# A change to a kernel

A Trainium2 kernel in raw Bass. Each change is traced through the code before it is run; then its result is given, and at the end why.

## The inputs

The reference program's inputs, by name, type and shape:

~~~text
x: float32 [64, 128, 256]
adj: int32 [64, 128, 128]
L0_gnn_ln1_g: float32 [256]
L0_gnn_ln1_b: float32 [256]
L0_gnn_ln2_g: float32 [256]
L0_gnn_ln2_b: float32 [256]
L0_gnn_wq: float32 [256, 256]
L0_gnn_bq: float32 [256]
L0_gnn_wk: float32 [256, 256]
L0_gnn_bk: float32 [256]
L0_gnn_wv: float32 [256, 256]
L0_gnn_bv: float32 [256]
L0_gnn_wo: float32 [256, 256]
L0_gnn_bo: float32 [256]
L0_gnn_w1: float32 [256, 1024]
L0_gnn_b1: float32 [1024]
L0_gnn_w2: float32 [1024, 256]
L0_gnn_b2: float32 [256]
L1_gnn_Wq: float32 [256, 256]
L1_gnn_Wk: float32 [256, 256]
L1_gnn_Wv: float32 [256, 256]
L1_gnn_Wo: float32 [256, 256]
L1_gnn_bo: float32 [256]
L1_gnn_gamma: float32 [256]
L1_gnn_beta: float32 [256]
~~~

## The kernel

This version passes the check below. Parts that the changes do not touch are left out, as marked.

~~~python
import concourse.bass as bass
from concourse import mybir
from contextlib import ExitStack
GRAPHS, NODES, D = 64, 128, 256
HEADS = 8
HD = D // HEADS
HIDDEN = 4 * D
PER = 4
GROUPS = GRAPHS // PER + 1
TOK = PER * NODES
KT = D // 128
HT = HIDDEN // 128
# ... lines 13 to 21 left out
def size(g):
    return 2 if isinstance(g, int) and g in (0, GROUPS - 1) else PER
# ... lines 24 to 27 left out
def pair0(g):
    return 0 if isinstance(g, int) and g == 0 else 2 * g - 1
def ln0(g):
    return 0 if isinstance(g, int) and g == 0 else 13 * g - 6
def ln_end(g):
    return ln0(g) + 3 * size(g) + 1
def is_last(g):
    return isinstance(g, int) and g == GROUPS - 1
def toks(g):
    return slice(0, NODES * size(g))
def of_pair(q):
    return slice(2 * q, 2 * q + 2)
def build(nc, x, adj, ln1_g, ln1_b, ln2_g, ln2_b, wq, bq, wk, bk, wv, bv, wo, bo, w1, b1, w2, b2,
# ... lines 41 to 43 left out
    def group_of(t, inner, g):
        if isinstance(g, int) and g == 0:
            return t[0:2].rearrange(f"b {inner} -> n b {inner[-1]}")
        if isinstance(g, int) and g == GROUPS - 1:
            return t[GRAPHS - 2:GRAPHS].rearrange(f"b {inner} -> n b {inner[-1]}")
        return t[2:GRAPHS - 2].rearrange(f"(g b) {inner} -> g n b {inner[-1]}", b=PER)[g - 1]
    with ExitStack() as ctx:
        def sb(name, shape, dt=f32):
            return ctx.enter_context(nc.sbuf_tensor(name, shape, dt))
        def sem(name):
            return ctx.enter_context(nc.semaphore(name))
# ... lines 55 to 74 left out
        xs = sb("xs", [128, PER, D])
# ... lines 76 to 82 left out
        x_bo = sb("x_bo", [128, PER, D])
        nx = sb("nx", [128, PER, D])
        nxT = parts("nxT", [128, KT, TOK])
# ... lines 86 to 95 left out
        x1_b2 = sb("x1_b2", [128, PER, D])
        n2T = parts("n2T", [128, KT, TOK])
        hT = parts("hT", [128, HT, TOK])
        x2 = sb("x2", [128, PER, D])
# ... lines 100 to 102 left out
        vo = sb("vo", [128, PER, D])
        p1 = sb("p1", [128, PER, NODES])
        p1T = sb("p1T", [128, PER, NODES])
        neg_max1 = sb("neg_max1", [128, PER])
        sum1 = sb("sum1", [128, PER])
        rsum1 = sb("rsum1", [128, PER])
        y = sb("y", [128, PER, D])
        own = {"x2": xs[:, 0:2, :], "y": xs[:, 2:4, :], "x2T_f": qT, "x2T": nxT, "tT": kT, "vo": x_bo,
               "p1": adj_s, "p1T": bias0}
# ... lines 112 to 122 stand in the diff
        def home(n, g):
            return (own if is_last(g) else usual)[n]
        def flat(t):
            return t.rearrange("p t n -> p (t n)")
        def square(t):
            return flat(t).rearrange("p (t n) -> p t n", t=KT)
# ... lines 129 to 131 left out
        raw["wo"] = kT[:, :, 2 * NODES:]
        w1_raw = (flat(x2T_f[:, :, :]), flat(tT[:, :, :]))
# ... lines 134 to 136 left out
        lns = {n: dict(stats=sb(f"stats{n}", [128, PER, 6]), mv=sb(f"mv{n}", [128, PER, 2]),
                       ve=sb(f"ve{n}", [128, PER]), rstd=sb(f"rstd{n}", [128, PER])) for n in (1, 2, 3, 4)}
# ... lines 139 to 168 left out
        x0_load, x_load = sem("x0_load"), sem("x_load")
# ... lines 170 to 178 left out
        pe_nxT = sem("pe_nxT")
        pe_k, pe_q, pe_v = sem("pe_k"), sem("pe_q"), sem("pe_v")
        pe_s, pe_pT, pe_av, pe_wo = sem("pe_s"), sem("pe_pT"), sem("pe_av"), sem("pe_wo")
        pe_n2T = sem("pe_n2T")
        pe_up, pe_down = sem("pe_up"), sem("pe_down")
# ... lines 184 to 186 left out
        act_nxT = sem("act_nxT")
        act_k, act_q, act_v = sem("act_k"), sem("act_q"), sem("act_v")
        act_p, act_pT = sem("act_p"), sem("act_pT")
# ... lines 190 to 194 left out
        act_p1, act_p1T = sem("act_p1"), sem("act_p1T")
        ln_dve = {n: sem(f"ln{n}_dve") for n in (1, 2, 3)}
        dve_nxT = sem("dve_nxT")
# ... lines 198 to 203 stand in the diff
        dve_h = sem("dve_h")
        dve_x2 = sem("dve_x2")
        dve_x2T = sem("dve_x2T")
# ... lines 207 to 215 left out
        pool_xbo, pool_x1b, pool_x2b = sem("pool_xbo"), sem("pool_x1b"), sem("pool_x2b")
# ... lines 217 to 219 left out
        VECS_ALL, ROWS_ALL, L1_ALL = 16 * len(vectors), 16 * len(row_loads), 16 * 4
        END = ((GROUPS - 2, 0), (GROUPS - 2, 1), (GROUPS - 1, 0))
        block = ctx.enter_context(nc.Block())
# ... lines 223 to 231 stand in the diff
                sp.dma_start(adj_i[:, 0:size(g), :], group_of(adj, "n k", g)).then_inc(adj_load, 16)
            def load_weight(n, dst, src):
                sp.dma_start(dst, src.rearrange("(t p) n -> p t n", p=128)).then_inc(w_load[n], 16)
# ... lines 235 to 240 stand in the diff
                    sp.dma_start(parked[q].rearrange("r b j a x -> j (r b) a x")[:, :, a, :],
                                 pT[32 * a:32 * a + 32, :, :, :].rearrange("p r b x -> p (r b) x")).then_inc(park_store[q], 16)
            def load_blocks(g, q):
                for u in pairs(g):
                    sp.wait_ge(park_store[u], 64 * g - 64)
                sp.dma_start(pT_of[q][:, :, :, :].rearrange("p r a x -> p r (a x)"),
                             parked[q].rearrange("r b j a x -> (b j) r (a x)")).then_inc(park_load[q], 16)
            def load_row(dst, src, signal):
                sp.dma_start(dst[:, :], src.rearrange("(a d) -> a d", a=1).to_broadcast([128, D])).then_inc(signal, 16)
            sp.dma_start(x_bo[:, 0:2, :], group_of(x, "n d", 0)).then_inc(x0_load, 16)
            load_weight("wk", raw["wk"], wk)
            for n, src, k in vectors[4:]:
                sp.dma_start(vec_rows[first_col[n]:first_col[n] + k, :], src.rearrange("(t p) -> t p", p=128)).then_inc(vec_load, 16)
            for n, src in (("wq", wq), ("wv", wv)):
                load_weight(n, raw[n], src)
            load_adj(0)
            load_x(1)
            load_weight("wo", raw["wo"], wo)
            load_row(rows["bo"], bo, bo_load)
            for t in range(KT):
                sp.dma_start(w1_raw[t], w1[128 * t:128 * t + 128]).then_inc(w_load["w1"], 16)
            for n, src in (("wq1", wq1), ("wk1", wk1), ("wv1", wv1), ("wo1", wo1)):
                sp.dma_start(raw[n], src.rearrange("(t p) n -> p t n", p=128)).then_inc(w_load["l1"], 16)
            load_adj(1)
            for i in range(2):
                load_weight("w2", w2_raw[i], w2[HIDDEN // 2 * i:HIDDEN // 2 * (i + 1)])
            for dst, src in row_loads:
                load_row(dst, src, row_load)
            load_adj(2)
# ... lines 270 to 294 stand in the diff
                sp.dma_start(out[graph0(GROUPS - 2) + 2 * q:graph0(GROUPS - 2) + 2 * q + 2].rearrange("b n d -> n b d"),
                             y[:, of_pair(q), :]).then_inc(out_store, 16)
            for b in range(2):
                sp.wait_ge(dve_out, PER + b + 1)
                sp.dma_start(out[GRAPHS - 2 + b], home("y", GROUPS - 1)[:, b, :]).then_inc(out_store, 16)
            sp.wait_ge(out_store, 16 * (GROUPS + 2))
        @block.tensor
        def _(pe):
# ... lines 303 to 308 left out
            def both(p, *index):
                return [part[index] for part in p]
# ... lines 311 to 340 left out
            def shifts_up(part):
# ... lines 342 to 344 left out
                else:
                    pe.wait_ge(dve_nxT, 4)
# ... lines 347 to 355 left out
            def l1_transpose(i):
                pe.wait_ge(w_load["l1"], L1_ALL)
                pe.wait_ge(*((dve_nxT, 4), (act_k, 4), (dve_h, 4))[i])
# ... lines 359 to 376 left out
            def norm_transpose(g):
                if isinstance(g, int) and g == 2:
                    pe.wait_ge(dve_l1, 1)
                pe.wait_ge(ln_dve[1], ln_end(g))
                if not (isinstance(g, int) and g < 3):
                    pe.wait_ge(act_p, 4 * pair0(g))
                for t in range(KT):
                    for b in range(size(g)):
                        last = tr(bank[at("nx", g)[t]][:, nodes(b)], nx[:, b, 128 * t:128 * t + 128], ident[:, :])
                    last.then_inc(pe_nxT, 1)
            def project_k(g, m):
                if isinstance(g, int) and g <= 2:
                    if g == 1:
                        pe.wait_ge(dve_nxT, 4)
                        pe.wait_ge(dve_shift, 7 + m)
# ... lines 392 to 397 stand in the diff
                               t == 0, t == KT - 1)
                last.then_inc(pe_k, 1)
            def project_q(g, m):
                if isinstance(g, int) and g < 3:
                    if m == 0 or g == 2:
                        pe.wait_ge(act_k, 2 * g + m + 1)
                    elif g == 1:
                        pe.wait_ge(act_l1, 1)
                for t in range(KT):
                    last = mm3(bank[at("q", g)[m]][:, toks(g)], both(wq_p, ALL, t, nodes(m)), both(nxT, ALL, t, toks(g)),
                               t == 0, t == KT - 1)
                last.then_inc(pe_q, 1)
            def project_v(g, q):
                if q == 0:
                    pe.wait_ge(dve_nxT, 2 * g + 2)
                if isinstance(g, int) and g == 1:
# ... lines 414 to 416 left out
                elif not (isinstance(g, int) and g < 3):
                    pe.wait_ge(*((dve_x1, pair0(g) - 1), (dve_vo, g - 2))[q])
# ... lines 419 to 422 left out
                last.then_inc(pe_v, 1)
            def scores(g, q):
# ... lines 425 to 427 left out
                if by_blocks(g):
                    if q == 1:
                        pe.wait_ge(act_p, 4 * pair0(g) + 4)
                    elif isinstance(g, int) and g == 2:
                        pe.wait_ge(dve_x1, pair0(g))
                elif q == 0:
                    pe.wait_ge(dve_x1, pair0(g))
# ... lines 435 to 437 left out
                for place in range(4):
                    b, t = 2 * q + place // 2, place % 2
                    for r in range(HPT):
                        part = slice(HD * r, HD * r + HD)
# ... lines 442 to 450 left out
            def attend(g, q):
                if by_blocks(g):
                    pe.wait_ge(park_load[q], 16 * g - 16)
                    if not is_last(g):
                        pe.wait_ge(dve_h, HT * g - HT + 7 + q)
# ... lines 456 to 484 left out
            def mlp_up(g, j, A):
                if j == 0:
                    pe.wait_ge(dve_n2T, 2 * g + 2)
                if is_last(g):
                    if j >= 4:
                        pe.wait_ge(dve_h, HT * g + j - 3)
                elif isinstance(g, int) and g == 0:
                    if j == 4:
                        pe.wait_ge(act_v, 2)
                    elif j == 6:
                        pe.wait_ge(dve_lo, SPLIT["qk1"])
                elif j == 2:
                    pe.wait_ge(dve_y, graph0(g) - 2 if not isinstance(g, int) or g > 1 else graph0(g))
                elif j == 3:
                    pe.wait_ge(dve_y, graph0(g))
                    if isinstance(g, int) and g == 1:
                        pe.wait_ge(act_v, pair0(g + 2))
                elif j >= 4:
                    pe.wait_ge(dve_h, HT * g + j - 3)
                for t in range(KT):
                    last = mm3(up_place(g, j), both(w1_p, ALL, t, nodes(j)), both(n2T, ALL, t, toks(g)),
                               t == 0, t == KT - 1)
                last.then_inc(pe_up, 1)
            def mlp_down(g, q, graphs=(0, 1)):
                if q == 0 and graphs[0] == 0:
                    pe.wait_ge(dve_h, HT * g + (7 if isinstance(g, int) and g == 0 else 5))
                for b in [2 * q + i for i in graphs]:
                    for i in range(HT):
                        j = hidden(g, i)
                        if b == 0:
                            pe.wait_ge(dve_h, HT * g + i + 1)
                        last = mm3(bank[at("down", g)[q]][:, row(b)], both(hT, ALL, j, nodes(b)), both(w2_p, ALL, j),
                                   i == 0, i == HT - 1)
                if graphs[-1] == 1:
                    last.then_inc(pe_down, 1)
            def last_down(g, b, tiles):
                if b == 0 and tiles[0] == 0:
                    pe.wait_ge(dve_h, HT * g + 5)
                for j in tiles:
                    if b == 0:
                        pe.wait_ge(dve_h, HT * g + j + 1)
                    last = mm3(bank[at("down", g)[b]][:, row(0)], both(hT, ALL, j, nodes(b)), both(w2_p, ALL, j),
                               j == 0, j == HT - 1)
                if tiles[-1] == HT - 1:
                    last.then_inc(pe_down, 1)
            def x2_transpose(g):
                pe.wait_ge(dve_x2, pair0(g) + (size(g) if is_last(g) else size(g) // 2))
# ... lines 532 to 555 left out
            def vo_project(g, q, P):
# ... lines 557 to 560 left out
                if P and q == 1:
                    pe.wait_ge(dve_x1, pair0(g + 1) + size(g + 1) // 2)
# ... lines 563 to 576 left out
            def attend1(g, q):
                if q == 0:
                    pe.wait_ge(act_p1T, g + 1)
                for b in (2 * q, 2 * q + 1):
                    last = mm(av1_place(g, b), home("p1T", g)[:, b, :], home("vo", g)[:, b, :], start=True, stop=True)
                    if is_last(g):
                        last.then_inc(pe_av1, 1)
                if not is_last(g):
                    last.then_inc(pe_av1, 1)
            def attend1_pairs(g):
                pe.wait_ge(act_vo, g + 1)
                if size(g) > 2:
                    pe.wait_ge(dve_vo, g)
# ... lines 590 to 600 stand in the diff
                project_q(gp, 1)
                attend(ga, 0)
                attend(ga, 1)
                scores(gp, 0)
                mlp_down(gb, 0)
                mlp_down(gb, 1, (0,))
                if size(gp) > 2:
                    scores(gp, 1)
                mlp_down(gb, 1, (1,))
                out_project(ga, 0)
                x2_transpose(gb)
                out_project(ga, 1)
                project_v(gp, 0)
                t_project(gb)
                vo_project(gb, 0, True)
                scores1(gb)
                vo_project(gb, 1, True)
                n2_transpose(ga, True)
                p1_transpose(gb)
                if size(gp) > 2:
                    project_v(gp, 1)
                pe.wait_ge(act_vo, gb + 1)
                attend1(gb, 0)
                pe.wait_ge(dve_vo, gb)
                if size(gp) > 2:
                    pe.wait_ge(act_v, pair0(gp) + 2)
                attend1(gb, 1)
            def first_turn():
# ... lines 629 to 636 left out
                pe.wait_ge(dve_x1, 2)
# ... lines 638 to 738 left out
            pe.wait_ge(dve_nxT, 2)
# ... lines 740 to 775 left out
        def _(act):
# ... lines 777 to 779 left out
            def identity(dst, src, **kw):
                return run(dst, src, ACT.Identity, **kw)
# ... lines 782 to 802 left out
                act.wait_ge(pe_l1, 1 + i)
                run(l1_T[n], bank[l1_bank[i]][:, :].rearrange("p (c d) -> p c d", c=KT), ACT.Identity).then_inc(act_l1, 1)
            def nxT_copy(g):
# ... lines 806 to 811 stand in the diff
                    act.wait_ge(pe_s, pair0(g))
                    if isinstance(g, int) and g == 1:
                        act.wait_ge(dve_wo, 1)
                run(kT[:, t, toks(g)], bank[at("k", g)[t]][:, toks(g)], ACT.Identity, bias=cols["bk"][:, t:t + 1]).then_inc(act_k, 1)
            def q_copy(g, t):
                act.wait_ge(pe_q, 2 * g + t + 1)
                run(qT[:, t, toks(g)], bank[at("q", g)[t]][:, toks(g)], ACT.Identity, bias=cols["bq"][:, t:t + 1]).then_inc(act_q, 1)
            def v_copy(g, q):
                act.wait_ge(pe_v, pair0(g) + q + 1)
                act.wait_ge(pe_av, pair0(g) - 1 if q == 0 and not (isinstance(g, int) and g < 2) else pair0(g))
                identity(v[:, of_pair(q), :, :],
                         bank[at("v", g)[q]][:, :].rearrange("p (b h d) -> p b h d", b=2, h=HEADS)).then_inc(act_v, 1)
            def exps(g, q, r):
# ... lines 825 to 830 left out
                for place in range(4):
                    scored, part = bank[r][:, NODES * place:NODES * place + NODES], p_s[:, r, place, :]
# ... lines 833 to 835 left out
                last.then_inc(act_p, 1)
# ... lines 837 to 842 left out
            def attn_high(g, q):
                act.wait_ge(pe_av, pair0(g) + q + 1)
                act.wait_ge(pe_wo, pair0(g))
                identity(avT_of[q][0], bank[at("av", g)[q]][:, :].rearrange("p (h n) -> p h n", h=4)).then_inc(act_attn, 1)
            def n2T_copy(g):
                for t in range(KT):
                    act.wait_ge(pe_n2T, 2 * g + t + 1)
                    identity(n2T[0][:, t, toks(g)], bank[at("n2", g)[t]][:, toks(g)]).then_inc(act_n2T, 1)
            def gelu(g, i):
# ... lines 852 to 856 left out
                else:
                    act.wait_ge(pe_up, HT * g + j + 1)
                h = up_place(g, j)
                run(h, h, ACT.Gelu, bias=cols["b1"][:, j:j + 1]).then_inc(act_h, 1)
                act.wait_ge(act_h, HT * g + i + 1)
                act.wait_ge(pe_down, pair0(g))
                identity(hT[0][:, j, toks(g)], h).then_inc(act_h_hi, 1)
            def x2T_copy(g, tiles=range(KT)):
                for t in tiles:
                    act.wait_ge(pe_x2T, 2 * g + t + 1)
                    identity(home("x2T_f", g)[:, t, toks(g)], bank[at("x2", g)[t]][:, toks(g)]).then_inc(act_x2T, 1)
            def x2T_high(g, tiles=range(KT)):
                for t in tiles:
                    act.wait_ge(act_x2T, 2 * g + t + 1)
                    identity(home("x2T", g)[0][:, t, toks(g)], home("x2T_f", g)[:, t, toks(g)]).then_inc(act_x2T_hi, 1)
            def last_x2T(g):
                for t in range(KT):
                    act.wait_ge(pe_x2T, 2 * g + t + 1)
                    identity(home("x2T", g)[0][:, t, toks(g)], bank[at("x2", g)[t]][:, toks(g)]).then_inc(act_x2T_hi, 1)
                for t in range(KT):
                    act.wait_ge(dve_x2T, 2 * g + t + 1)
                    identity(home("x2T_f", g)[:, t, toks(g)], bank[at("x2", g)[t]][:, toks(g)]).then_inc(act_x2T, 1)
            def t_copy(g):
                act.wait_ge(pe_t, 2 * g + 1)
                run(home("tT", g)[:, 0, toks(g)], bank[at("t", g)[0]][:, toks(g)], ACT.Identity).then_inc(act_t, 1)
# ... lines 882 to 891 left out
            def p1T_copy(g):
                act.wait_ge(pe_p1T, g + 1)
                run(home("p1T", g)[:, 0:size(g), :], bank[at("p1", g)][:, toks(g)].rearrange("p (b n) -> p b n", b=size(g)),
                    ACT.Identity).then_inc(act_p1T, 1)
# ... lines 896 to 905 stand in the diff
                run(probe[:, :], minus_half[:, 0:1], ACT.Exp)
                q_copy(gp, 0)
                q_copy(gp, 1)
                attn_high(ga, 0)
                attn_high(ga, 1)
                for r in range(HPT):
                    exps(gp, 0, r)
                if whole:
                    exps(gp, 1, 0)
                    exps(gp, 1, 1)
                for t in range(KT):
                    x2T_copy(gb, (t,))
                    x2T_high(gb, (t,))
                if whole:
                    exps(gp, 1, 2)
                    exps(gp, 1, 3)
                v_copy(gp, 0)
                t_copy(gb)
                vo_copy(gb)
                exps1(gb)
                n2T_copy(ga)
                p1T_copy(gb)
                if whole:
                    v_copy(gp, 1)
# ... lines 930 to 1069 left out
        def _(dve):
            V = nc.vector
            V.memset(minus_half[:, :], -0.5).then_inc(dve_half, 1)
# ... lines 1073 to 1077 left out
            def shifts_kq():
                dve.wait_ge(pe_shift, 1)
                V.tensor_tensor(cols["bk"], bank[2][:, 0:KT], cols["bk"], ALU.add).then_inc(dve_shift, 1)
                V.tensor_tensor(cols["bq"], bank[2][:, KT:2 * KT], cols["bq"], ALU.add).then_inc(dve_shift, 1)
                dve.wait_ge(dve_shift, 3)
                V.tensor_scalar(cols["bq"], cols["bq"], SCALE0, None, ALU.mult).then_inc(dve_shift, 1)
            def shift_v():
                dve.wait_ge(pe_shift, 2)
                V.tensor_tensor(cols["bv"], bank[5][:, 0:KT], cols["bv"], ALU.add).then_inc(dve_shift, 1)
                dve.wait_ge(dve_shift, 5)
                dve.wait_ge(dve_lo, SPLIT["wq"])
                V.tensor_copy(bv_cols, cols["bv"][:, :, None].to_broadcast([128, KT, 128])).then_inc(dve_shift, 1)
            def shift_bo():
                dve.wait_ge(pe_shift, 3)
                dve.wait_ge(bo_load, 16)
                V.tensor_tensor(rows["bo"][:, :], bank[5][:, 0:D], rows["bo"][:, :], ALU.add).then_inc(dve_shift, 1)
            def shifts_up(part):
                dve.wait_ge(pe_shift, 4 + part)
                first, last = UP_PARTS[part]
                V.tensor_tensor(cols["b1"][:, first:last], bank[up_shift_bank[part]][:, first:last],
                                cols["b1"][:, first:last], ALU.add).then_inc(dve_shift, 1)
# ... lines 1099 to 1113 left out
            def l1_copy(i, n):
                dve.wait_ge(pe_l1, 1 + i)
                V.tensor_copy(l1_T[n], bank[l1_bank[i]][:, :].rearrange("p (c d) -> p c d", c=KT)).then_inc(dve_l1, 1)
# ... lines 1117 to 1120 left out
            def sums(n, g, src, graphs):
                for b in graphs:
                    V.bn_stats(ln_of(n, g)["stats"][:, b, :], src[:, b, :]).then_inc(ln_dve[n], 1)
            def moments(n, g):
                t, s, k = ln_of(n, g), ln_dve[n], size(g)
                dve.wait_ge(s, ln0(g) + k)
                dve.sem_inc(stand_dve, 1)
                for b in range(k):
                    V.bn_aggr(t["mv"][:, b, :], t["stats"][:, b, :]).then_inc(s, 1)
                dve.wait_ge(s, ln0(g) + 2 * k)
                dve.wait_ge(ln_pool[n], g)
                V.tensor_scalar(t["ve"][:, 0:k], t["mv"][:, 0:k, 1], EPS, None, ALU.add).then_inc(s, 1)
            def normed(n, g, src, dst):
                t, s = ln_of(n, g), ln_dve[n]
                dve.wait_ge(ln_pool[n], g + 1)
                dve.sem_inc(stand_dve, 1)
                for b in range(size(g)):
                    V.tensor_scalar(dst[:, b, :], src[:, b, :], t["mv"][:, b, 0:1], t["rstd"][:, b:b + 1],
                                    ALU.subtract, ALU.mult).then_inc(s, 1)
            def x_of(g):
                return x_bo if isinstance(g, int) and g == 0 else xs
            def sums1(g):
                if isinstance(g, int) and g == 0:
                    dve.wait_ge(x0_load, 16)
                else:
# ... lines 1146 to 1157 stand in the diff
                if q == 0 and r == 0:
                    dve.wait_ge(pool_bias, g + 1)
                    if not by_blocks(g):
                        dve.wait_ge(pe_av, pair0(g))
                dve.sem_inc(stand_dve, 1)
                for place in range(4):
                    scored = bank[r][:, NODES * place:NODES * place + NODES]
                    last = V.tensor_tensor_reduce(
                        scored if by_blocks(g) else p_s[:, r, place, :], scored,
                        bias0[:, 2 * q + place // 2, :], -1.0, -3.0 * MASKED, ALU.add, ALU.min, neg_max[:, r, place:place + 1])
                last.then_inc(dve_s, 1)
            def inverse(g, q, r):
                dve.wait_ge(act_p, 4 * (pair0(g) + q) + r + 1)
                V.reciprocal(rsum[:, r, :], psum[:, r, :]).then_inc(dve_r, 1)
            def divided(g, q, r):
# ... lines 1173 to 1175 left out
                V.tensor_tensor(p_s[:, r, :, :], bank[r][:, :].rearrange("p (h n) -> p h n", h=4),
                                rsum[:, r, :, None].to_broadcast([128, 4, NODES]), ALU.mult).then_inc(dve_p, 1)
# ... lines 1178 to 1186 left out
            def pT_copy(g, q, r):
                dve.wait_ge(pe_pT, 4 * (pair0(g) + q) + r + 1)
                V.tensor_copy(pT_of[q][:, r, :, :], bank[r][:, :].rearrange("p (h n) -> p h n", h=4)).then_inc(dve_pT, 1)
# ... lines 1190 to 1196 left out
            def residual1(g, q, B):
                dve.wait_ge(pe_wo, pair0(g) + q + 1)
                if q == 0:
                    dve.wait_ge(pool_xbo, g + 1)
                    if B:
                        dve.wait_ge(pool_x1b, g)
                V.tensor_tensor(x1[:, of_pair(q), :], bank[at("wo", g)[q]][:, :].rearrange("p (b d) -> p b d", b=2),
                                x_bo[:, of_pair(q), :], ALU.add).then_inc(dve_x1, 1)
            def sums2(g, q):
                dve.wait_ge(dve_x1, pair0(g) + q + 1)
# ... lines 1207 to 1212 stand in the diff
                    dve.wait_ge(act_n2T, 2 * g + t + 1)
                    low(n2T[1][:, t, toks(g)], bank[at("n2", g)[t]][:, toks(g)], n2T[0][:, t, toks(g)]).then_inc(dve_n2T, 1)
            def h_low(g, i):
                j = hidden(g, i)
                dve.wait_ge(act_h_hi, HT * g + i + 1)
                low(hT[1][:, j, toks(g)], up_place(g, j), hT[0][:, j, toks(g)]).then_inc(dve_h, 1)
            def last_residual2(g, b):
                dve.wait_ge(pe_down, pair0(g) + b + 1)
                if b == 0:
                    dve.wait_ge(pool_x1b, g + 1)
                V.tensor_tensor(home("x2", g)[:, b, :], bank[at("down", g)[b]][:, 0:D], x1_b2[:, b, :], ALU.add).then_inc(dve_x2, 1)
            def residual2(g, q):
                dve.wait_ge(pe_down, pair0(g) + q + 1)
# ... lines 1226 to 1228 left out
                V.tensor_tensor(home("x2", g)[:, of_pair(q), :], bank[at("down", g)[q]][:, :].rearrange("p (b d) -> p b d", b=2),
                                x1_b2[:, of_pair(q), :], ALU.add).then_inc(dve_x2, 1)
            def x2T_low(g):
                for t in range(KT):
                    dve.wait_ge(act_x2T_hi, 2 * g + t + 1)
                    x_p = home("x2T", g)
                    low(x_p[1][:, t, toks(g)], bank[at("x2", g)[t]][:, toks(g)], x_p[0][:, t, toks(g)]).then_inc(dve_x2T, 1)
            def t_copy(g):
                dve.wait_ge(pe_t, 2 * g + 2)
                V.tensor_copy(home("tT", g)[:, 1, toks(g)], bank[at("t", g)[1]][:, toks(g)]).then_inc(dve_t, 1)
# ... lines 1239 to 1246 left out
            def vo_copy(g, q=1):
                dve.wait_ge(pe_vo, pair0(g) + q + 1)
                V.tensor_copy(vo[:, of_pair(q), :], bank[at("vo", g)[q]][:, :].rearrange("p (b d) -> p b d", b=2)).then_inc(dve_vo, 1)
            def inverse_sums1(g):
                dve.wait_ge(act_p1, graph0(g) + size(g))
                V.reciprocal(rsum1[:, 0:size(g)], sum1[:, 0:size(g)]).then_inc(dve_r1, 1)
            def residual3(g, q):
# ... lines 1254 to 1260 left out
                for b in (2 * q, 2 * q + 1):
                    if is_last(g):
                        dve.wait_ge(pe_av1, pair0(g) + b + 1)
                    V.scalar_tensor_tensor(out=home("y", g)[:, b, :], in0=av1_place(g, b),
                                           scalar=rsum1[:, b:b + 1], in1=home("x2", g)[:, b, :],
                                           op0=ALU.mult, op1=ALU.add).then_inc(dve_y, 1)
# ... lines 1267 to 1272 left out
            def end_sums(u):
# ... lines 1274 to 1276 left out
                for b in (2 * q, 2 * q + 1):
                    V.bn_stats(ln_of(3, g)["stats"][:, b, :], home("y", g)[:, b, :]).then_inc(end_dve, 1)
            def end_moments(u):
# ... lines 1280 to 1282 left out
                dve.wait_ge(ln_pool[3], GROUPS - 2)
                dve.sem_inc(stand_dve, 1)
                for b in (2 * q, 2 * q + 1):
                    V.bn_aggr(t["mv"][:, b, :], t["stats"][:, b, :]).then_inc(end_dve, 1)
                dve.wait_ge(end_dve, 7 * u + 4)
                V.tensor_scalar(t["ve"][:, of_pair(q)], t["mv"][:, of_pair(q), 1], EPS, None, ALU.add).then_inc(end_dve, 1)
            def end_gained(u):
# ... lines 1290 to 1292 left out
                for b in (2 * q, 2 * q + 1):
                    V.scalar_tensor_tensor(out=o[:, b, :], in0=o[:, b, :], scalar=t["mv"][:, b, 0:1], in1=rows["gamma"][:, :],
                                           op0=ALU.subtract, op1=ALU.mult).then_inc(end_dve, 1)
            def end_shifted(u):
                g, q = END[u]
                o, t = home("y", g), ln_of(3, g)
                dve.wait_ge(end_pool, u + 1)
                dve.wait_ge(end_dve, 7 * u + 7)
# ... lines 1301 to 1316 stand in the diff
                h_low(gb, 7)
                norm3(gc)
                attn_low(ga, 0)
# ... lines 1320 to 1414 left out
            def second_turn():
# ... lines 1416 to 1426 left out
                h_low(1, 3)
                moments(3, 0)
                h_low(1, 4)
                h_low(1, 5)
                norm3(0)
                h_low(1, 6)
                h_low(1, 7)
# ... lines 1434 to 1437 left out
                    inverse(2, 1, r)
                    if r:
                        blocks(2, 1, r - 1)
# ... lines 1441 to 1447 stand in the diff
                attn_low(2, 1)
                biased(3, 0, 0)
                residual1(2, 0, True)
# ... lines 1451 to 1458 left out
                moments(2, 2)
# ... lines 1460 to 1532 left out
            V.tensor_copy(vec_cols[:, :], bank[4][:, 0:COLS]).then_inc(dve_cols, 1)
            dve.wait_ge(dve_cols, 1)
            V.tensor_scalar(ln1_gs[:, :], cols["ln1_g"], SCALE0, None, ALU.mult).then_inc(dve_shift, 1)
# ... lines 1536 to 1562 left out
            moments(2, 0)
# ... lines 1564 to 1569 left out
                biased(1, 0, r)
            divided(1, 0, 0)
            low_w2(0)
            divided(1, 0, 1)
# ... lines 1574 to 1582 stand in the diff
            P = nc.gpsimd
            P.memset(ident[:, :], 0.0).then_inc(pool_ident, 1)
            pool.wait_ge(pool_ident, 1)
            P.affine_select(out=ident[:, :], in_=ident[:, :], compare_op=ALU.not_equal, fill=1.0, base=0,
                            pattern=[[-1, 128]], channel_multiplier=1).then_inc(pool_ident, 1)
            def row_of(n, k):
                return rows[n][:, None, :].to_broadcast([128, k, D])
            def rstd(n, g):
                k = size(g)
                pool.wait_ge(ln_dve[n], ln0(g) + 2 * k + 1)
                t = ln_of(n, g)
                P.tensor_tensor(t["rstd"][:, 0:k], t["ve"][:, 0:k], minus_half[:, 0:k], ALU.pow).then_inc(ln_pool[n], 1)
            def end_rstd(u):
# ... lines 1596 to 1598 left out
                P.tensor_tensor(t["rstd"][:, of_pair(q)], t["ve"][:, of_pair(q)], minus_half[:, of_pair(q)], ALU.pow).then_inc(end_pool, 1)
            def adjacency(g):
# ... lines 1601 to 1604 left out
                P.tensor_copy(adj_g[:, 0:k, :], adj_i[:, 0:k, :]).then_inc(pool_adj, 1)
                pool.wait_ge(pool_adj, g + 1)
                pool.sem_inc(stand_pool, 1)
                P.tensor_scalar(pen0[:, 0:k, :], adj_g[:, 0:k, :], 0.0, MASKED, ALU.is_le, ALU.mult).then_inc(pool_pen0, 1)
            def edges(g):
# ... lines 1610 to 1613 left out
                P.tensor_scalar(adj_s[:, 0:k, :], adj_g[:, 0:k, :], 0.1, None, ALU.mult).then_inc(pool_edge, 1)
                pool.wait_ge(pool_edge, 2 * g + 1)
                P.tensor_tensor(adj_s[:, 0:k, :], adj_s[:, 0:k, :], adj_g[:, 0:k, :], ALU.mult).then_inc(pool_edge, 1)
            def bias(g):
# ... lines 1618 to 1621 left out
                P.tensor_tensor(bias0[:, 0:k, :], adj_s[:, 0:k, :], pen0[:, 0:k, :], ALU.add).then_inc(pool_bias, 1)
            def mask1(g):
# ... lines 1624 to 1627 left out
                P.tensor_scalar(pen1[:, 0:k, :], adj_f[:, 0:k, :], 0.0, MASKED, ALU.is_equal, ALU.mult).then_inc(pool_pen1, 1)
            def move_up(g):
# ... lines 1630 to 1633 left out
                P.tensor_copy(adj_f[:, 0:k, :], adj_g[:, 0:k, :]).then_inc(pool_adj_f, 1)
            def first_x_plus_bo():
                pool.wait_ge(ln_dve[1], ln_end(0))
                pool.wait_ge(dve_shift, 7)
# ... lines 1638 to 1646 stand in the diff
                if isinstance(g, int) and g == 0:
                    pool.wait_ge(row_load, ROWS_ALL)
                    pool.wait_ge(pe_l1_mm, 1)
                else:
                    pool.wait_ge(dve_x2, pair0(g))
                P.tensor_tensor(x1_b2[:, 0:k, :], x1[:, 0:k, :], row_of("b2", k), ALU.add).then_inc(pool_x1b, 1)
            def x2_plus_bo(g):
# ... lines 1654 to 1656 left out
                P.tensor_tensor(x[:, 0:k, :], x[:, 0:k, :], row_of("bo1", k), ALU.add).then_inc(pool_x2b, 1)
            def gain(g, graphs):
                pool.wait_ge(ln_dve[3], ln_end(g) - size(g) + graphs)
                o = home("y", g)
                P.tensor_tensor(o[:, 0:graphs, :], o[:, 0:graphs, :], row_of("gamma", graphs), ALU.mult).then_inc(pool_out, 1)
            def offset(g, graphs):
                pool.wait_ge(pool_out, 2 * g + 1)
                o = home("y", g)
                P.tensor_tensor(o[:, 0:graphs, :], o[:, 0:graphs, :], row_of("beta", graphs), ALU.add).then_inc(pool_out, 1)
# ... lines 1666 to 1669 left out
            def first_turn():
                rstd(1, 2)
                pool.wait_ge(ln_dve[1], ln_end(2))
# ... lines 1673 to 1676 left out
                rstd(2, 1)
                pool.wait_ge(ln_dve[2], ln_end(1))
# ... lines 1679 to 1684 left out
            def second_turn():
                rstd(1, 3)
                pool.wait_ge(ln_dve[1], ln_end(3))
                adjacency(3)
                edges(3)
                rstd(3, 0)
                gain(0, 2)
                offset(0, 2)
# ... lines 1693 to 1698 stand in the diff
                rstd(2, 2)
                pool.wait_ge(ln_dve[2], ln_end(2))
                normal(3, 0, 2)
                normal(3, 0, 3)
                x_plus_bo(3)
                x1_plus_b2(2)
                mask1(2)
# ... lines 1706 to 1714 stand in the diff
                rstd(3, gc)
                gain(gc, size(gc))
                offset(gc, size(gc))
                for r in range(HPT):
                    normal(gp, 0, r)
                x2_plus_bo(gb)
                if size(gp) > 2:
                    for r in range(3):
                        normal(gp, 1, r)
                rstd(2, ga)
                pool.wait_ge(ln_dve[2], ln_end(ga))
                if size(gp) > 2:
                    normal(gp, 1, 3)
                x_plus_bo(gp)
                x1_plus_b2(ga)
                mask1(ga)
                move_up(gp)
            def last_turn(ga, gb, gc):
                rstd(3, gc)
                pool.wait_ge(ln_dve[3], ln_end(gc))
# ... lines 1735 to 1737 left out
                pool.wait_ge(ln_dve[2], ln_end(ga))
# ... lines 1739 to 1749 left out
            rstd(1, 1)
            pool.wait_ge(ln_dve[1], ln_end(1))
# ... lines 1752 to 1755 left out
            rstd(2, 0)
            pool.wait_ge(ln_dve[2], ln_end(0))
            x_plus_bo(1)
            mask1(0)
            move_up(1)
# ... lines 1761 to 1769 stand in the diff
        'L0_gnn_w2', 'L0_gnn_b2', 'L1_gnn_Wq', 'L1_gnn_Wk', 'L1_gnn_Wv', 'L1_gnn_Wo', 'L1_gnn_bo',
        'L1_gnn_gamma', 'L1_gnn_beta']
def kernel(**inputs):
# ... lines 1773 to 1778 left out
    for name in _INS:
        a = _np.ascontiguousarray(inputs[name])
        arrays[f"in_{name}"] = a
        args.append(nc.dram_tensor(f"in_{name}", a.shape, _mybir.dt.from_np(a.dtype), kind="ExternalInput").ap())
    args.append(nc.dram_tensor("out_0", (GRAPHS, NODES, D), _mybir.dt.float32, kind="ExternalOutput").ap())
# ... lines 1784 to 1786 left out
~~~

## The check

Each version is built for the chip and then run in the instruction-level simulator with its race detector on. The run must end, and the outputs must be finite and agree with the reference within bounds. A version can fail by a data race, a semaphore race, a deadlock, NaN or inf, wrong values, a read of memory that it has not written, or a refusal by the build. The simulator fills memory that was never written with NaN and refuses most reads of bytes that still belong to an earlier tile.

## Change 1, to the kernel above

~~~diff
--- before.py
+++ after.py
@@ -112,11 +112,21 @@
         usual = {"x2": x2, "y": y, "x2T_f": x2T_f, "x2T": x2T, "tT": tT, "vo": vo, "p1": p1, "p1T": p1T}
         pT_of = (pT, p_s)
         parked = nc.dram_tensor("parked", (2, HPT, NODES // 32, 32, NODES // 32, NODES), f32).ap()
+        parked_x = nc.dram_tensor("parked_x", (KT, 4, 32, NODES // 32, PER, 32), f32).ap()
+        parked_end = nc.dram_tensor("parked_end", (KT, 4, 32, NODES // 32, 2, 32), f32).ap()
+        def parked_of(g):
+            return parked_end if is_last(g) else parked_x
+        def nx_ahead(g):
+            return not (isinstance(g, int) and g < 4)
         def by_blocks(g):
             return not (isinstance(g, int) and g < 2)
         def pT_part(g, q, r, place):
             t = pT_of[q]
             return t[:, r, :, 32 * place:32 * place + 32] if by_blocks(g) else t[:, r, place, :]
+        def nx_landed(g, t):
+            return hT[0][:, 4 + t, toks(g)].bitcast(f32).rearrange("p (a b i) -> p b a i", a=4, b=size(g))
+        def nx_split(part, g, t):
+            return part[:, t, toks(g)].rearrange("p (b a i) -> p b a i", a=4, b=size(g))
         def blocks_done(g, q, r):
             return 4 * (pair0(g) - pair0(2) + q) + r + 1
         avT_of = ([a[:, :, :] for a in avT], [h[:, 0, :].rearrange("p (h n) -> p h n", h=4) for h in n2T])
@@ -198,6 +208,7 @@
         dve_s, dve_r, dve_p = sem("dve_s"), sem("dve_r"), sem("dve_p")
         pool_p = sem("pool_p")
         dve_blocks = sem("dve_blocks")
+        dve_xblocks, nx_store, nx_load, xbo_load = sem("dve_xblocks"), sem("nx_store"), sem("nx_load"), sem("xbo_load")
         park_store, park_load = [sem(f"park_store{q}") for q in range(2)], [sem(f"park_load{q}") for q in range(2)]
         dve_pT, dve_attn, dve_x1 = sem("dve_pT"), sem("dve_attn"), sem("dve_x1")
         dve_n2T = sem("dve_n2T")
@@ -223,9 +234,12 @@
         @block.sync
         def _(sp):
             def load_x(g):
-                if not (isinstance(g, int) and g <= 1):
+                if not (isinstance(g, int) and g <= 4):
+                    sp.wait_ge(dve_xblocks, 2 * g - 8)
+                elif g > 1:
                     sp.wait_ge(ln_dve[1], ln0(g))
-                    sp.wait_ge(pool_xbo, g)
+                    if g < 4:
+                        sp.wait_ge(pool_xbo, g)
                 sp.dma_start(xs[:, 0:size(g), :], group_of(x, "n d", g)).then_inc(x_load, 16)
             def load_adj(g):
                 sp.wait_ge(pool_bias, g)
@@ -235,6 +249,22 @@
             def store(g):
                 sp.wait_ge(pool_out, 2 * g + 2)
                 sp.dma_start(group_of(out, "n d", g), y[:, 0:size(g), :]).then_inc(out_store, 16)
+            def load_xbo(g):
+                sp.wait_ge(dve_x1, pair0(g))
+                sp.dma_start(x_bo[:, 0:size(g), :], group_of(x, "n d", g)).then_inc(xbo_load, 16)
+            def store_nx(g):
+                sp.wait_ge(dve_xblocks, 2 * g - 6)
+                if not (isinstance(g, int) and g == 4):
+                    sp.wait_ge(nx_load, 16 * g - 64)
+                for a in range(NODES // 32):
+                    sp.dma_start(parked_of(g).rearrange("t c j a b i -> j (t c) a (b i)")[:, :, a, :],
+                                 nx[32 * a:32 * a + 32, :, :].rearrange("p b d -> p (b d)")[:, 0:size(g) * D].rearrange(
+                                     "p (u x) -> p u x", u=KT * 4)).then_inc(nx_store, 16)
+            def load_nx(g):
+                sp.wait_ge(nx_store, 64 * g - 192)
+                sp.wait_ge(pe_down, pair0(g - 2))
+                sp.dma_start(hT[0][:, 4:6, toks(g)].bitcast(f32),
+                             parked_of(g).rearrange("t c j a b i -> (c j) t (a b i)")).then_inc(nx_load, 16)
             def store_blocks(g, q):
                 sp.wait_ge(dve_blocks, blocks_done(g, q, HPT - 1))
                 for a in range(NODES // 32):
@@ -270,25 +300,40 @@
             load_x(2)
             load_adj(3)
             load_x(3)
+            load_x(4)
             store_blocks(2, 0)
+            store(0)
+            load_adj(4)
             store_blocks(2, 1)
             for q in range(2):
                 load_blocks(2, q)
+            store_nx(4)
+            load_x(5)
+            load_nx(4)
+            load_xbo(3)
+            for q in range(2):
+                store_blocks(3, q)
+            for q in range(2):
+                load_blocks(3, q)
             def turn(gp, gc):
                 if not is_last(gp):
+                    store_nx(gp + 1)
+                    if not is_last(gp + 1):
+                        load_x(gp + 2)
                     load_adj(gp + 1)
                 store(gc)
                 store_blocks(gp, 0)
                 if not is_last(gp):
-                    load_x(gp + 1)
+                    load_nx(gp + 1)
+                load_xbo(gp)
+                if not is_last(gp):
                     store_blocks(gp, 1)
                 for q in pairs(gp):
                     load_blocks(gp, q)
-            turn(3, 0)
-            with sp.Fori(3, GROUPS - 3) as g:
+            with sp.Fori(3, GROUPS - 4) as g:
                 turn(g + 1, g - 2)
-            turn(GROUPS - 2, GROUPS - 5)
-            turn(GROUPS - 1, GROUPS - 4)
+            for g in range(GROUPS - 3, GROUPS):
+                turn(g, g - 3)
             store(GROUPS - 3)
             for q in range(2):
                 sp.wait_ge(dve_out, 2 * q + 2)
@@ -392,6 +437,8 @@
                     if g == 2 and m == 1:
                         pe.wait_ge(act_v, pair0(g) + 1)
                 elif m == 0:
+                    if nx_ahead(g):
+                        pe.wait_ge(act_p, 4 * pair0(g))
                     pe.wait_ge(dve_nxT, 2 * g + 2)
                 for t in range(KT):
                     last = mm3(bank[at("k", g)[m]][:, toks(g)], both(wk_p, ALL, t, nodes(m)), both(nxT, ALL, t, toks(g)),
@@ -590,11 +637,8 @@
                 for q in pairs(g):
                     attend1(g, q)
             def turn(gp, ga, gb):
-                for j in range(6):
+                for j in range(HT):
                     mlp_up(gb, j, True)
-                norm_transpose(gp)
-                mlp_up(gb, 6, True)
-                mlp_up(gb, 7, True)
                 project_k(gp, 0)
                 project_k(gp, 1)
                 project_q(gp, 0)
@@ -806,6 +850,11 @@
                 for t in range(KT):
                     act.wait_ge(pe_nxT, 2 * g + t + 1)
                     identity(nxT[0][:, t, toks(g)], bank[at("nx", g)[t]][:, toks(g)]).then_inc(act_nxT, 1)
+            def nx_high(g):
+                act.wait_ge(nx_load, 16 * g - 48)
+                act.wait_ge(pe_v, pair0(g))
+                for t in range(KT):
+                    identity(nx_split(nxT[0], g, t), nx_landed(g, t)).then_inc(act_nxT, 1)
             def k_copy(g, t):
                 act.wait_ge(pe_k, 2 * g + t + 1)
                 if t == 0:
@@ -896,10 +945,11 @@
             def turn(gp, ga, gb):
                 whole = size(gp) > 2
                 run(probe[:, :], minus_half[:, 0:1], ACT.Gelu)
-                for j in range(5):
+                nx_high(gp)
+                for j in range(4):
                     gelu(gb, j)
-                nxT_copy(gp)
-                for j in range(5, HT):
+                act.wait_ge(dve_nxT, 2 * gp + 2)
+                for j in range(4, HT):
                     gelu(gb, j)
                 k_copy(gp, 0)
                 k_copy(gp, 1)
@@ -1146,12 +1196,30 @@
                     dve.wait_ge(x_load, 16 * g)
                 sums(1, g, x_of(g), range(size(g)))
             def norm1(g):
-                if not (isinstance(g, int) and g < 2):
+                if nx_ahead(g):
+                    normed(1, g, xs, xs)
+                    return
+                if not g < 2:
                     dve.wait_ge(pe_n2T, 2 * g - 2)
                 normed(1, g, x_of(g), nx)
+            def xblocks(g):
+                dve.wait_ge(ln_dve[1], ln_end(g))
+                if isinstance(g, int) and g == 4:
+                    dve.wait_ge(pe_nxT, 2 * g)
+                else:
+                    dve.wait_ge(pe_n2T, 2 * g - 4)
+                k = size(g)
+                turned = flat(nx[:, :, :])[:, 0:k * D].rearrange("p (t c b i) -> p t b c i", t=KT, c=4, b=k)
+                for t in range(KT):
+                    V.transpose(turned[:, t], xs[:, 0:k, 128 * t:128 * t + 128].rearrange(
+                        "p b (c j) -> p b c j", c=4)).then_inc(dve_xblocks, 1)
             def nxT_low(g):
                 for t in range(KT):
                     dve.wait_ge(act_nxT, 2 * g + t + 1)
+                    if nx_ahead(g):
+                        V.tensor_tensor(nx_split(nxT[1], g, t), nx_landed(g, t), nx_split(nxT[0], g, t).bitcast(f32),
+                                        ALU.subtract).then_inc(dve_nxT, 1)
+                        continue
                     low(nxT[1][:, t, toks(g)], bank[at("nx", g)[t]][:, toks(g)], nxT[0][:, t, toks(g)]).then_inc(dve_nxT, 1)
             def biased(g, q, r):
                 dve.wait_ge(pe_s, pair0(g) + q + 1)
@@ -1207,6 +1275,8 @@
                 dve.sem_inc(stand_dve, 1)
                 sums(2, g, x1, (2 * q, 2 * q + 1))
             def norm2(g):
+                if not (isinstance(g, int) and g < 2):
+                    dve.wait_ge(nx_store, 64 * (GROUPS - 4) if isinstance(g, int) and g > GROUPS - 3 else 64 * g - 64)
                 normed(2, g, x1, nx)
             def n2T_low(g):
                 for t in range(KT):
@@ -1301,16 +1371,22 @@
                 for b in (2 * q, 2 * q + 1):
                     V.scalar_tensor_tensor(out=o[:, b, :], in0=o[:, b, :], scalar=t["rstd"][:, b:b + 1], in1=rows["beta"][:, :],
                                            op0=ALU.mult, op1=ALU.add).then_inc(dve_out, 1)
-            def turn(gp, ga, gb, gc):
+            def turn(gp, ga, gb, gc, gn):
                 whole = size(gp) > 2
-                sums1(gp)
-                moments(1, gp)
+                nxT_low(gp)
+                if gn is not None:
+                    sums1(gn)
+                    moments(1, gn)
                 h_low(gb, 0)
-                norm1(gp)
-                for j in range(1, 5):
-                    h_low(gb, j)
+                h_low(gb, 1)
+                if gn is not None:
+                    norm1(gn)
+                h_low(gb, 2)
+                if gn is not None:
+                    xblocks(gn)
+                h_low(gb, 3)
+                h_low(gb, 4)
                 sums3(gc)
-                nxT_low(gp)
                 moments(3, gc)
                 h_low(gb, 5)
                 h_low(gb, 6)
@@ -1441,7 +1517,11 @@
                 nxT_low(3)
                 blocks(2, 1, 3)
                 residual2(1, 1)
+                sums1(4)
+                moments(1, 4)
                 x2T_low(1)
+                norm1(4)
+                xblocks(4)
                 t_copy(1)
                 biased1(1)
                 attn_low(2, 0)
@@ -1574,9 +1654,10 @@
             low_w2(1)
             first_turn()
             second_turn()
-            with dve.Fori(3, GROUPS - 2) as g:
-                turn(g + 1, g, g - 1, g - 2)
-            turn(GROUPS - 1, GROUPS - 2, GROUPS - 3, GROUPS - 4)
+            with dve.Fori(3, GROUPS - 3) as g:
+                turn(g + 1, g, g - 1, g - 2, g + 2)
+            turn(GROUPS - 2, GROUPS - 3, GROUPS - 4, GROUPS - 5, GROUPS - 1)
+            turn(GROUPS - 1, GROUPS - 2, GROUPS - 3, GROUPS - 4, None)
             last_turn(GROUPS - 1, GROUPS - 2, GROUPS - 3)
         @block.gpsimd
         def _(pool):
@@ -1638,9 +1719,13 @@
                 P.tensor_tensor(x_bo[:, 0:2, :], x_bo[:, 0:2, :], row_of("bo", 2), ALU.add).then_inc(pool_xbo, 1)
             def x_plus_bo(g):
                 k = size(g)
-                pool.wait_ge(x_load, 16 * g)
-                pool.wait_ge(dve_x1, pair0(g))
-                P.tensor_tensor(x_bo[:, 0:k, :], xs[:, 0:k, :], row_of("bo", k), ALU.add).then_inc(pool_xbo, 1)
+                if isinstance(g, int) and g < 3:
+                    pool.wait_ge(x_load, 16 * g)
+                    pool.wait_ge(dve_x1, pair0(g))
+                else:
+                    pool.wait_ge(xbo_load, 16 * g - 32)
+                x = xs if isinstance(g, int) and g < 3 else x_bo
+                P.tensor_tensor(x_bo[:, 0:k, :], x[:, 0:k, :], row_of("bo", k), ALU.add).then_inc(pool_xbo, 1)
             def x1_plus_b2(g):
                 k = size(g)
                 pool.wait_ge(dve_x1, pair0(g) + k // 2)
@@ -1693,6 +1778,8 @@
                 bias(3)
                 for r in range(HPT):
                     normal(2, 1, r)
+                rstd(1, 4)
+                pool.wait_ge(ln_dve[1], ln_end(4))
                 x2_plus_bo(1)
                 normal(3, 0, 0)
                 normal(3, 0, 1)
@@ -1706,9 +1793,10 @@
                 move_up(3)
                 for r in range(HPT):
                     normal(3, 1, r)
-            def turn(gp, ga, gb, gc):
-                rstd(1, gp)
-                pool.wait_ge(ln_dve[1], ln_end(gp))
+            def turn(gp, ga, gb, gc, gn):
+                if gn is not None:
+                    rstd(1, gn)
+                    pool.wait_ge(ln_dve[1], ln_end(gn))
                 adjacency(gp)
                 edges(gp)
                 bias(gp)
@@ -1761,9 +1849,10 @@
             x1_plus_b2(0)
             first_turn()
             second_turn()
-            with pool.Fori(3, GROUPS - 2) as g:
-                turn(g + 1, g, g - 1, g - 2)
-            turn(GROUPS - 1, GROUPS - 2, GROUPS - 3, GROUPS - 4)
+            with pool.Fori(3, GROUPS - 3) as g:
+                turn(g + 1, g, g - 1, g - 2, g + 2)
+            turn(GROUPS - 2, GROUPS - 3, GROUPS - 4, GROUPS - 5, GROUPS - 1)
+            turn(GROUPS - 1, GROUPS - 2, GROUPS - 3, GROUPS - 4, None)
             last_turn(GROUPS - 1, GROUPS - 2, GROUPS - 3)
 _INS = ['x', 'adj', 'L0_gnn_ln1_g', 'L0_gnn_ln1_b', 'L0_gnn_ln2_g', 'L0_gnn_ln2_b', 'L0_gnn_wq', 'L0_gnn_bq',
         'L0_gnn_wk', 'L0_gnn_bk', 'L0_gnn_wv', 'L0_gnn_bv', 'L0_gnn_wo', 'L0_gnn_bo', 'L0_gnn_w1', 'L0_gnn_b1',
~~~

### Trace

1. Hunks in order.
   - DRAM scratch `parked_x`, `parked_end`; views `nx_landed` (f32 view of `hT[0]` tiles 4, 5) and `nx_split`.
   - Four semaphores: `dve_xblocks`, `nx_store`, `nx_load`, `xbo_load`.
   - SP: new `load_x` guards; `load_xbo`, `store_nx`, `load_nx`; reordered prelude; loop `Fori(3, 13)` plus turns 14 to 16.
   - PE: `project_k` gains an `act_p` wait; `norm_transpose` leaves `turn`.
   - ACT: `nx_high` replaces `nxT_copy`; a `dve_nxT` wait after four gelus.
   - DVE: in-place `norm1` on `xs`, `xblocks`, new `nxT_low`, an `nx_store` wait in `norm2`, a turn with `gn`, loop `Fori(3, 14)`.
   - Pool: `x_plus_bo` reads `x_bo` from group 3; `rstd(1, gn)`; the same loop split.

2. Layout. GROUPS is 17, with sizes 2, 4 (fifteen times), 2. `xblocks` takes `xs[32a+i, b, 128t+32c+j]`; 32×32 block transposes put it at partition 32a+j, place (t, c, b, i) of `nx`. `store_nx` writes partitions 32a..32a+31 as `j (t c) (b i)`, so `parked[t,c,j,a,b,i]` holds node 32a+i, feature 128t+32c+j. `load_nx` reads `(c j) t (a b i)`: partition 32c+j is the feature. `nx_landed` turns (a b i) into b, a, i, and `nx_split` is (b, a, i) over tokens. The values match. For group 16, k=2: u=8 and x=64 over 512 elements, `parked_end` has b=2, and 256 tokens land per tile. The extents agree.

3. Operands. Are the new APs legal? Each engine AP has at most three free dims. The Trainium skill (DVE scalar operands) describes tensor_tensor as three 3-D patterns, and the subtraction has b, a, i. The transposes run SBUF to SBUF in 32×32 blocks. SBUF-side DMA partitions stay in dim 0. The dtype of `parts` is left out; an f32 bitcast keeping i=32 needs 4-byte elements, consistent with `nx_split(...).bitcast(f32)` beside hi/lo parts.

4. `xs`. `load_x(4)` waits `ln_dve[1] >= ln0(4)` = 46 = `ln_end(3)`, the end of `norm1(3)`. Does Pool still read x of group 3 there? `x_plus_bo(3)` now selects `x_bo`, and `x_plus_bo(2)` was covered by `load_x(3)` waiting `pool_xbo` 3. `load_x(5)` waits `dve_xblocks` 2, group 4's two transposes. A middle one, `load_x(10)`: 12 = six groups 4..9. `load_x(16)`: 24 = twelve groups 4..15. The in-place norm is followed by `dve.wait_ge(ln_dve[1], ln_end(g))` before the transposes.

5. `nx`, shared by the blocks and norm2. `xblocks(4)` waits `pe_nxT` 8, all four transposed groups 0..3; `norm1(3)` had already waited for group 1's n2 transposes. `xblocks(5)` waits `pe_n2T` 6, groups 0..2. `norm2(2)` waits `nx_store` 64, the four DMAs of group 4; `norm2(3)` waits 128; `norm2(14)` waits 832 = 13·64. For 15 and 16, `64 * (GROUPS - 4)` is 832 too. Before `xblocks(g+1)`, the preceding norm2 has waited for store g. Every turn of `nx` is ordered.

6. DRAM scratch. `store_nx(5)` waits `nx_load` 16, group 4's load; `store_nx(16)` waits 192 = 12·16. `load_nx(4)` waits 64, `load_nx(16)` waits 832. Can a later store's partial counts satisfy a load's wait? No later store is issued before that load has landed, so the full counts are unambiguous. `load_nx(g+1)` needs a later `pe_down`, behind the consumption of group g, so `nx_load` is unambiguous as well.

7. `hT[0]` tiles 4, 5. `load_nx(4)` waits `pe_down` `pair0(2)` = 3: groups 0 and 1 fully multiplied. `load_nx(16)` waits 27 = 1+26, through group 13. Next writer: `gelu(gb, 4)` in turn gp. ACT runs `nx_high(gp)`, gelus 0..3, then `act.wait_ge(dve_nxT, 2 * gp + 2)`, so both readers are finished. `hidden` is left out, so whether its first four indices avoid 4 and 5 is not printed; `mlp_up` issues j ascending and its waits count `dve_h` as j-3, which fits the identity order in these turns. The DVE reader waits `act_nxT`, behind ACT's `nx_load` wait.

8. `nxT`. `nx_high(g)` waits `pe_v >= pair0(g)`, the preceding group's last project_v. `nxT_low` writes the low part behind `act_nxT`, so it inherits that order. `project_k` waits `dve_nxT` 2g+2.

9. PSUM. `dve_nxT` now comes before the h_low calls instead of after five. Does `project_k` lose a bank guard? The removed `norm_transpose` carried `act_p >= 4*pair0(g)`, and `project_k` now carries it. The bank table is left out. `mlp_up` 4..7 wait for `dve_h` of j-4, `attend(ga, 0)` and `attend(ga, 1)` wait for 7 and 8, `mlp_down` for 5: users of the up banks carry their own waits. Removed nx transposes also leave no PSUM reader behind. Earlier-turn DVE and ACT reads still precede `nxT_low` and `nx_high` in those queues, which the Trainium skill (TensorE page) calls strict FIFO. No printed conflict remains.

10. `x_bo`. `load_xbo(3)` waits `dve_x1` 5: both residual1 calls of group 2 are done. Pool then waits 16·3-32 = 16; group 16 waits 224 = 14·16. `load_xbo(16)` waits 31. `own["vo"] = x_bo` for group 16 is used only after that group's residual.

11. LN scalars. `moments(1, 4)` waits `ln_pool[1]` 4, met by `rstd(1, 3)`. `rstd(1, 4)` waits 46+8+1 = 55; `norm1(4)` waits `ln_pool[1]` 5. Pool's `ln_end(4)` is 59. Every group from 5 to 15 gets one rstd in the loop with `g + 2`, and 16 in the peeled turn.

12. Deadlock around the prelude. SP: `load_x(4)` needs `norm1(3)`; `store(0)` needs `offset(0)`; `load_adj(4)` needs `bias(3)`, which Pool does before `normal(2,1,r)`, hence before the blocks for `store_blocks(2, 1)`. Then `load_blocks(2, q)` lets PE attend group 2; DVE `residual2(1, 1)` leads to `sums1(4)`, `rstd(1, 4)`, `xblocks(4)`, then `store_nx(4)`. `load_xbo(3)` needs `residual1(2, 1)`, after `xblocks(4)` on DVE and not dependent on it. No cycle closes.

13. Steady turn gp=4. `load_nx(4)` and x of group 5 come from the prelude. ACT `nx_high(4)` enables `nxT_low(4)`; gelus 0..3 feed h_low 0..3, so `mlp_up` 7 (`dve_h` +4) proceeds; DVE norm1(5) needs only Pool's first instruction. SP: `store_nx(5)`, `load_x(6)`, `load_adj(5)`, `store(1)`, `store_blocks(4, 0)`, `load_nx(5)` after down(2), `load_xbo(4)` after residual1(3), whose x_bo was loaded in the prelude. `norm2(3)` needs `store_nx(5)`, already at the head of the turn. Turn 16 has `gn=None`, and SP skips nx work; `load_xbo(16)` still runs. Trips: SP covers gp 4..13 then 14, 15, 16; DVE and Pool 4..14 then 15, 16.

14. Weighing. No printed line gives a fault. The riskiest new access is the DMA into `hT[0][:, 4:6]`, closed in front by `sp.wait_ge(pe_down, pair0(g - 2))` and behind by ACT's `dve_nxT` wait. The remaining risk lies in the hidden bank table, `hidden` and the unseen parts of the second turn. The forecast is that the version passes.

Verdict before the run: it passes the check (chance of passing: 80 in 100).

### Result

The version passed the check. It also gave the right result on a Trainium2 chip.

## Why change 1 passed

A near version deadlocked:

~~~text
DeadlockException: Deadlock detected!
simulate(): machine quiescent with 23 timeline(s) still parked — deadlock:
  core 0 I-1493: parked on SemWait { wait: SyncWait { sync_type: semaphore, id: 184, ant_name: Some("dve_h"), wait_mode: sem_ge_reg, wait_value: None, wait_reg: Some("PE_tmp_1490") }, receive_overhead_ns: 29 }
  core 0 I-3198: parked on SemWait { wait: SyncWait { sync_type: semaphore, id: 137, ant_name: Some("pe_up"), wait_mode: sem_ge_reg, wait_value: None, wait_reg: Some("Activation_tmp_3195") }, receive_overhead_ns: 8 }
[cut]
~~~

From that version to this one:

~~~diff
--- before.py
+++ after.py
@@ -309,4 +309,5 @@
                 load_blocks(2, q)
             store_nx(4)
+            load_x(5)
             load_nx(4)
             load_xbo(3)
~~~

The easiest place to break is the hand-off of `xs` one group earlier than before. In the first SP turn (group 4), `store_nx(gp + 1)` comes first and waits for `dve_xblocks` 4. That count needs `xblocks(5)`, which follows `sums1(5)` on the vector queue, and `sums1(5)` waits for `x_load` 80.

The loads of groups 1 to 4 give only 64. The fifth comes from the prelude's `load_x(5)`, which itself waits only for `dve_xblocks` 2, met by `xblocks(4)`. Each later turn up to group 14's then issues `load_x(gp + 2)` one turn ahead.

The near version lacks exactly that line. SP would sit in `store_nx(5)`, in front of every further x load, while the vector engine sits in `sums1(5)`. This comes before `h_low(2, 0)` in the turn, so `mlp_up(2, 4)`, which needs `dve_h` 17, stops, and so does the gelu that needs `pe_up`.

The message shows a wait on `dve_h` with a PE register and one on `pe_up` with an Activation register. They are likely these victims; the SP and vector waits are not in the printed lines, so they are traced from the code.

The deciding rule is from the code: each queue runs its waits in program order, so a load must not stand behind a wait that needs it.

The trace in hindsight. The forecast was right. Step 13 decided it: "x of group 5 come from the prelude" names the load whose absence deadlocks, and step 4 gives its guard, `dve_xblocks` 2. Step 13 did not spell out the `x_load` 80 wait behind it, and step 14 named the DMA into `hT[0]` as riskiest instead.

Step 3 rested on the unprinted dtype of `parts`, step 7 on `hidden`, step 9 on the bank table, and step 12 on unprinted parts of the second turn. The pass settles those doubts as far as the check sees them, and the separate chip run gave the right result.

To carry over. When a load is moved ahead by one group in a software pipeline, count the load semaphore up to the first steady turn and check that the prelude issues every load which that turn's first wait depends on, before the queue reaches that wait.
